# A change to a kernel

A Trainium2 kernel in raw Bass. Each change is traced through the code before it is run; then its result is given, and at the end why.

## The inputs

From the reference program:

~~~python
kernel_name = 'mk_metaformer_d2_conv_nhwc768_r2_d189d4'
~~~

The reference program's inputs, by name, type and shape:

~~~text
x: float32 [1, 32, 32, 384]
L0_conv_qkv_w: float32 [384, 1152]
L0_conv_qkv_b: float32 [1152]
L0_conv_proj_w: float32 [384, 384]
L0_conv_proj_b: float32 [384]
L0_conv_rel_pos_h: float32 [63, 32]
L0_conv_rel_pos_w: float32 [63, 32]
L0_ffn_Wr: float32 [384, 8]
L0_ffn_br: float32 [8]
L0_ffn_Wgu: float32 [8, 384, 768]
L0_ffn_bgu: float32 [8, 768]
L0_ffn_Wd: float32 [8, 384, 384]
L0_ffn_bd: float32 [8, 384]
L1_conv_w_qkv: float32 [640, 384]
L1_conv_w_out: float32 [384, 384]
L1_ffn_Wg_s: float32 [1, 384, 768]
L1_ffn_Wu_s: float32 [1, 384, 768]
L1_ffn_Wd_s: float32 [1, 768, 384]
L1_ffn_Wg_r: float32 [8, 384, 768]
L1_ffn_Wu_r: float32 [8, 384, 768]
L1_ffn_Wd_r: float32 [8, 768, 384]
L1_ffn_W_router: float32 [384, 8]
L1_ffn_expert_bias: float32 [8]
~~~

## The kernel

This version passes the check below. Parts that the changes do not touch are left out, as marked.

~~~python
from contextlib import ExitStack
import concourse.bass as bass
from concourse import mybir
F32 = mybir.dt.float32
F32R = mybir.dt.float32r
I32 = mybir.dt.int32
U32 = mybir.dt.uint32
ACT = mybir.ActivationFunctionType
ALU = mybir.AluOpType
AX = mybir.AxisListType
P = 128
GRID = 32
T = GRID * GRID
NT = T // P
C = 384
# ... lines 16 to 21 left out
HALF = T // BANK
WIN = 7
MASKED = -float(2 ** 100)
E = 8
TOP = 2
ALPHA, LIMIT = 1.702, 7.0
ROUTED_BLOCKS = (TOP * T + E * (P - 1)) // P
# ... lines 29 to 31 left out
        self.eng, self.sem, self.n, self.off = eng, sem, 0, None
    def value(self):
        return self.n if self.off is None else self.off + self.n
    def wait(self, ins):
        self.n += 1
        ins.then_inc(self.sem, 1)
        self.eng.wait_ge(self.sem, self.value())
# ... lines 39 to 47 left out
        self.layer, self.I, self.slots = layer, inner, slots
        self.IC = inner // P
        self.blocks = ROUTED_BLOCKS
        self.blocks_before = layer * ROUTED_BLOCKS
def build(nc, x, qkv_w, qk_b, v_b, proj_w, proj_b, rel_both, Wr0, br0, Wgu0, bgu0, Wd0, bd0,
          w_qkv1, w_out1, Wg_s, Wu_s, Wd_s, Wg_r, Wu_r, Wd_r, Wr1, br1, out):
    ctx = ExitStack()
    base = [nc.sbuf_base + (-nc.sbuf_base) % 64]
    top = [0]
    def sb(name, shape, dt=F32):
        size = 2 if dt == mybir.dt.bfloat16 else 4
        for n in shape[1:]:
            size *= n
        t = nc.alloc_sbuf_tensor_at(name, shape, dt, offset=base[0])
        base[0] += size + (-size) % 64
        top[0] = max(top[0], base[0])
        return t
    moes = [Moe(0, 384, 4), Moe(1, 768, 2)]
    with ctx:
        def sem(name):
            return ctx.enter_context(nc.semaphore(name))
        X = sb("X", [P, NT, C])
        lane = base[0]
        Xn = sb("Xn", [P, NT, C])
        expS = nc.alloc_sbuf_tensor_at("expS", [P, 4, 2 * BANK], F32, offset=lane)
        k_part0 = nc.alloc_sbuf_tensor_at("k_part0", [P, 2, 2, T], F32R, offset=lane)
        base[0] = lane + 4 * 4 * 2 * BANK
        XnT = sb("XnT", [P, KC, T])
        ident = sb("ident", [P, P])
        before = sb("before", [P, P])
# ... lines 78 to 88 left out
        iota_blk = sb("iota_blk", [P, 32])
# ... lines 90 to 93 left out
        top8i = sb("top8i", [P, NT, 8], U32)
        top_f = sb("top_f", [P, NT, 2])
        gap = sb("gap", [P, NT])
# ... lines 97 to 103 stand in the diff
        place = sb("place", [P, NT, E])
# ... lines 105 to 111 stand in the diff
        shared_base = base[0]
        qk_bias = sb("qk_bias", [P, 2 * KC])
# ... lines 114 to 118 left out
        rel_diff = nc.alloc_sbuf_tensor_at("rel_diff", [P, GRID, GRID, G], F32, offset=base[0])
# ... lines 120 to 127 left out
        def at(name, shape, offset, dt=F32):
            size = 4
            for n in shape[1:]:
                size *= n
            assert arena + offset + size <= nc.sbuf_usable_end, (name, arena + offset + size, nc.sbuf_usable_end)
            return nc.alloc_sbuf_tensor_at(name, shape, dt, offset=arena + offset)
        Q_HI, Q_LO, RH_HI, RH_LO, RW_HI, RW_LO = range(6)
        parts0 = at("parts0", [P, KC, 6, T], 0, F32R)
        PARTS = 4 * KC * 6 * T
# ... lines 137 to 143 stand in the diff
        Wproj = [at("Wproj0", [P, KC, C], PARTS + 3 * STACK)]
        sum_exp2 = at("sum_exp2", [P, BANK], PARTS + 3 * STACK + 4 * KC * C)
        weighted_exp2 = at("weighted_exp2", [P, BANK], PARTS + 3 * STACK + 4 * KC * C + 4 * BANK)
        exp_acc = at("exp_acc", [P, 2, G, BANK], 2 * PARTS // KC)
        expS2 = at("expS2", [P, 2, 2 * BANK], 2 * PARTS // KC + 4 * 2 * G * BANK)
        Wgu, Wd = [at("Wgu0", [P, 4, KC, 768], 0)], [at("Wd0", [P, 4, 3, C], 36864)]
        bgu = at("bgu", [P, 4, 768], 55296)
        bd = at("bd", [P, 4, C], 67584)
# ... lines 152 to 170 left out
        shared_gu = at("shared_gu", [P, KC, 2 * I1], 55296)
        shared_d = at("shared_d", [P, I1 // P, C], 73728)
# ... lines 173 to 183 left out
        xn_lo.append(at("xn_lo2", [P, T], 123904, F32R))
        base[0] = shared_base
        got = nc.alloc_sbuf_tensor_at("got", [P, 4, TOP, C], F32, offset=shared_base)
# ... lines 187 to 195 stand in the diff
        part_rows = nc.dram_tensor("part_rows", [KC, 6, P, T], F32, kind="Internal").ap()
        k_rows = nc.dram_tensor("k_rows", [KC, 2, P, T], F32, kind="Internal").ap()
# ... lines 198 to 216 left out
        xn_ready = sem("xn_ready")
# ... lines 218 to 246 left out
        sums_psum = sem("sums_psum")
        weighted_copied = sem("weighted_copied")
        sums_copied = sem("sums_copied")
        inverted = sem("inverted")
# ... lines 251 to 258 stand in the diff
        gap_ready = sem("gap_ready")
# ... lines 260 to 268 stand in the diff
        gu_hi_ready = sem("gu_hi_ready")
        gu_lo_ready = sem("gu_lo_ready")
        shared_psum = sem("shared_psum")
# ... lines 272 to 275 left out
        w_in = sem("w_in")
        xb_in = [sem(f"xb_in{n}") for n in range(4)]
        bT_psum = sem("bT_psum")
# ... lines 279 to 286 left out
        y_dve = sem("y_dve")
        y_stored = [sem("y_stored0"), sem("y_stored1")]
# ... lines 289 to 294 left out
        W_LOAD = [16 * 4, 16 * 3]
        W_BEFORE = [0, E * W_LOAD[0]]
# ... lines 297 to 335 left out
        def rel_views(kind, lo, a, bank):
            src = PS[:, bank, 0:4 * KC * GRID].rearrange("p (r c n) -> p c r n", r=4, c=KC)
# ... lines 338 to 341 left out
        PV_BEFORE = [0, KC * U[0]]
        TILES = G * NT // HALF
        BLOCKS = KC * HALF
# ... lines 345 to 348 left out
        TAIL_CUTS = 4
# ... lines 350 to 387 left out
        def normalised_before(hb):
            return (BLOCKS - 1 + TAIL_CUTS) * (hb // BLOCKS) + hb % BLOCKS
# ... lines 390 to 402 left out
        def all_blocks(eng, step):
            for b in range(FIRST):
                step(b, b % 4, 4)
            with eng.Fori(0, TURNS) as i:
                for n in range(4):
                    step(i * 4 + (FIRST + n), (FIRST + n) % 4, 4)
            for b in range(LAST, ROUTED_BLOCKS):
                step(b, b % 4, ROUTED_BLOCKS - 1 - b)
# ... lines 411 to 417 left out
        def _(sp):
# ... lines 419 to 428 left out
            sp.dma_start(v_bias[:, :], v_b.partition_broadcast(P)).then_inc(bias_in, 16)
            sp.dma_start(p_bias[:, :], proj_b.partition_broadcast(P)).then_inc(bias_in, 16)
# ... lines 431 to 439 stand in the diff
                placing[done.name] = placing.get(done.name, 0) + 1
            def place_heads(dst, rows, c, kind, done):
                order = "(g p) t -> p g t" if kind == "qk" else "(p g) t -> p g t"
                place(dst, rows.rearrange(order, g=G), done)
            def place_direct(dst, src, kind, done):
                for g in range(G):
                    rows = src[D * g:D * g + D] if kind == "qk" else src[g:P:G]
                    place(dst[:, g, :], rows.bitcast(F32), done)
            def place_same(dst, rows, done):
                place(dst, rows.rearrange("p (a t) -> p a t", a=1).broadcast_to([rows.shape[0], G, T]), done)
# ... lines 450 to 466 left out
                check(b, B_DMAS[0][c])
            def store_parts(c):
# ... lines 469 to 495 stand in the diff
            place_direct(QA[0][0][3 * D:P], q_part(0, 0, False), "qk", a_in[0])
            sp.wait_ge(job_dve, job_number(0, "k", 0))
# ... lines 498 to 521 left out
            sp.wait_ge(b_in[0], placed(B_DMAS, 0, 0))
            stack_from_rows(1)
            sp.wait_ge(v_psum, NT)
# ... lines 525 to 536 stand in the diff
                    place_direct(QA[1][s][lo:lo + D], q_part(1, c, False), "qk", a_in[s])
                place_direct(QB[1][s][0:D], q_part(1, c, True), "qk", b_in[s])
            for half in range(HALF):
                cols = slice(half * BANK, (half + 1) * BANK)
                done_a, done_b = (a_early, b_early) if half == 0 else (a_in[0], b_in[0])
                sp.wait_ge(job_dve, JOBS[0] + JOBS[1] // HALF * half + 2)
                for lo in (0, D * 3):
                    for g in range(G):
                        place(QA[1][0][lo:lo + D, g, cols], q_part(1, 0, False)[D * g:D * g + D, cols].bitcast(F32), done_a)
# ... lines 546 to 557 left out
            sp.wait_ge(v_psum, 2 * NT)
            sp.dma_start(Wproj[1][:, :, :], w_out1.rearrange("(k p) n -> p k n", p=P)).then_inc(wproj_in, 16)
            sp.wait_ge(score_psum, 2 * (PV_BEFORE[1] + U[1]))
# ... lines 561 to 567 stand in the diff
                sp.dma_start(out_view[:, t, :], X[:, t, :]).then_inc(out_done, 16)
            sp.wait_ge(out_done, 16 * NT)
        @block.gpsimd
        def _(pool):
            st = Steps(pool, pool_step)
            st.wait(pool.memset(ident[:, :], 0.0))
# ... lines 574 to 580 stand in the diff
            for g in range(G):
                rows = slice(D * g, D * g + D)
                st.wait(pool.tensor_scalar(relh_bd[rows, :, g], rel_t[rows, 0, :], REL_SCALE, None, ALU.mult))
                st.wait(pool.tensor_scalar(relw_bd[rows, :, g], rel_t[rows, 1, :], REL_SCALE, None, ALU.mult))
            window = bass.AP(relh_bd, 0, [[relh_bd[:, :, :].ap[0][0], P], [G, GRID], [G, GRID], [1, G]])
            first = relh_bd[:, 0:GRID, :].rearrange("p i (a g) -> p i a g", a=1).broadcast_to([P, GRID, GRID, G])
            st.wait(pool.tensor_tensor(rel_diff[:, :, :, :], window, first, ALU.subtract))
            pool.sem_inc(rel_ready, 1)
            st.wait(pool.memset(ones[:, :], 1.0))
            st.wait(pool.affine_select(out=before[:, :], in_=ones[:, :], compare_op=ALU.is_gt, fill=0.0,
                                       base=0, pattern=[[1, P]], channel_multiplier=-1))
            st.wait(pool.iota(iota_e[:, :], pattern=[[1, E]], base=0, channel_multiplier=0,
                              allow_small_or_imprecise_dtypes=True))
# ... lines 594 to 599 stand in the diff
            kc = key_const[:, :].rearrange("p (h w) -> p h w", w=GRID)
            st.wait(pool.memset(key_const[:, :], 0.0))
            st.wait(pool.affine_select(out=kc[D:2 * D], in_=kc[D:2 * D], compare_op=ALU.not_equal, fill=1.0,
                                       base=-(GRID - 1), pattern=[[1, GRID], [0, GRID]], channel_multiplier=1))
            st.wait(pool.affine_select(out=kc[2 * D:3 * D], in_=kc[2 * D:3 * D], compare_op=ALU.not_equal, fill=1.0,
                                       base=-(GRID - 1), pattern=[[0, GRID], [1, GRID]], channel_multiplier=1))
# ... lines 606 to 608 left out
            for lo, hi, start, slope in ((0, 3, 0, 0), (3, 28, 0, 1), (28, 32, 25, 0)):
                n = hi - lo
                for rows, by_row in ((slice(D, 2 * D), True), (slice(2 * D, 3 * D), False)):
                    view = mc[rows, lo:hi, :] if by_row else mc[rows, :, lo:hi]
                    pat = (lambda s: [[s, n], [0, GRID]]) if by_row else (lambda s: [[0, GRID], [s, n]])
                    st.wait(pool.affine_select(out=view, in_=view, compare_op=ALU.is_ge, fill=MASKED,
                                               base=GRID - 1 - start, pattern=pat(-slope), channel_multiplier=-1))
                    st.wait(pool.affine_select(out=view, in_=view, compare_op=ALU.is_ge, fill=MASKED,
                                               base=start + WIN - 1 - (GRID - 1), pattern=pat(slope),
                                               channel_multiplier=1))
            pool.sem_inc(pool_const, 1)
            for layer in range(2):
                if layer == 0:
                    pool.wait_ge(bias_in, 16 * 2)
                    pool.wait_ge(xn_ready, NT)
                    pool.tensor_tensor(X[:, :, :], X[:, :, :],
                                       p_bias[:, :].rearrange("p (a c) -> p a c", a=1).broadcast_to([P, NT, C]),
                                       ALU.add).then_inc(x_biased, 1)
                    for t in range(NT):
                        pool.wait_ge(v_copied, t + 1)
                        pool.tensor_tensor(V[:, t, :], V[:, t, :], v_bias[:, :], ALU.add).then_inc(v_biased, 1)
                if layer:
                    for half in range(HALF):
                        cols = slice(half * BANK, (half + 1) * BANK)
                        pool.wait_ge(job_dve, JOBS[0] + JOBS[1] // HALF * half + 1)
                        for dst, src in ((KS[1][0][0:D], k_part(1, 0, False)), (KS[1][0][3 * D:P], k_part(1, 0, True))):
                            for g in range(G):
                                pool.dma_start(dst[:, g, cols].bitcast(F32),
                                               src[D * g:D * g + D, cols].bitcast(F32)).then_inc(k_in[1] if half else k_early, 16)
                def accumulate(hb, v):
# ... lines 639 to 643 left out
                    if v == 1 and hb >= 2:
                        pool.wait_ge(sums_psum, hb - 1)
# ... lines 646 to 657 left out
                def normalise(hb, cuts):
# ... lines 659 to 661 left out
                    for i in range(cuts):
                        pool.wait_ge(inverted, normalised_before(hb) + i + 1)
                        at_half = hb % HALF * BANK + i * n
                        pool.tensor_tensor(attT[:, hb // HALF % KC, at_half:at_half + n], weighted[:, i * n:(i + 1) * n],
                                           sums[:, i * n:(i + 1) * n], ALU.mult).then_inc(normalised, 1)
                def accumulate_windows(hb, v):
# ... lines 668 to 673 left out
                    elif v == 0:
                        pool.wait_ge(sums_psum, hb - 1)
                    pool.wait_ge(exp_done, 2 * (PV_BEFORE[1] + number + 1))
                    for kind, lo, hi in additions(hb, v):
                        if kind == "copy":
                            pool.tensor_copy(acc[:, :, :, lo:hi], exps[:, :, :, lo:hi]).then_inc(summed_pool, 1)
                        else:
                            pool.wait_ge(summed_pool, added_through(hb, v - 1))
                            pool.tensor_tensor(acc[:, :, :, lo:hi], acc[:, :, :, lo:hi], exps[:, :, :, lo:hi],
                                               ALU.add).then_inc(summed_pool, 1)
                for hb in range(BLOCKS * layer, BLOCKS * (layer + 1)):
# ... lines 685 to 690 left out
                    if hb > BLOCKS * layer:
                        normalise(hb - 1, 1)
# ... lines 693 to 741 stand in the diff
                    if t >= 4 or layer:
                        pool.wait_ge(added, NT * layer + max(t - 3, 0))
                    for k in range(TOP):
                        pool.indirect_dma_start(
                            got[:, t % 4, k, :], None, ys[:, :],
                            bass.IndirectOffsetOnAxis(ap=row_i[:, k, t:t + 1], axis=0)).then_inc(got_in[t % 4], 16)
        @block.scalar
        def _(act):
# ... lines 750 to 766 left out
            for layer in range(2):
                if layer:
                    act.wait_ge(y_dve, ROUTED_BLOCKS)
# ... lines 770 to 775 left out
                for n, (kind, a, b) in enumerate(jobs(layer)):
# ... lines 777 to 796 left out
                    dst, src = rel_views(kind, False, a, bank)
                    act.activation(dst, src, ACT.Copy).then_inc(hi_act, 1)
                base = PV_BEFORE[layer]
# ... lines 800 to 926 left out
                def step(b, place, more):
                    par = place % 2
                    copy_hT(b, par)
                    if more >= 2:
                        copy_xT(b + 2, par)
                    if more >= 1:
                        gate(b + 1, 1 - par)
# ... lines 934 to 938 left out
        def _(dve):
            st = Steps(dve, dve_step)
            def normalise(n, half, eps):
                tiles = range(NT // 2 * half, NT // 2 * (half + 1))
                ts = slice(tiles[0], tiles[-1] + 1)
# ... lines 944 to 961 left out
            for layer in range(2):
# ... lines 963 to 970 left out
                for n, (kind, a, b) in enumerate(jobs(layer)):
# ... lines 972 to 981 left out
                    else:
                        dst, src = rel_views(kind, True, a, bank)
                        hi, _ = rel_views(kind, False, a, bank)
                        dve.tensor_tensor(dst, src, hi.bitcast(F32), ALU.subtract).then_inc(job_dve, 1)
                def maxima(hb, some):
                    for i in some:
# ... lines 988 to 991 left out
                        if hb == 0:
                            src, dst = PS[:, bank:bank + 2, :], nmax[:, c, NT * g + qt:NT * g + qt + 1]
                        elif layer == 0:
                            src, dst = PS[:, bank, :], nmax_part[:, i % HALF, g, qt % (NT // HALF):qt % (NT // HALF) + 1]
                        else:
                            src, dst = PS[:, bank, 0:hi - lo], nmax[:, c, NT * g + qt:NT * g + qt + 1]
# ... lines 998 to 1062 left out
                if layer:
                    for half in range(HALF):
                        cols = slice(half * BANK, (half + 1) * BANK)
                        for kc in range(KC):
                            dve.wait_ge(xn_hi_ready, KC * half + kc + 1)
                            dve.tensor_tensor(xn_lo[kc][:, cols], XnT[:, kc, cols], xn_hi[:, kc, cols].bitcast(F32),
                                              ALU.subtract).then_inc(xn_lo_ready, 1)
# ... lines 1070 to 1078 left out
                dve.tensor_tensor(gap[:, :], top8[:, :, 1], top8[:, :, 0], ALU.subtract).then_inc(gap_ready, 1)
# ... lines 1080 to 1085 left out
                dve.tensor_tensor(picked[:, :, :], chosen[:, 0], chosen[:, 1], ALU.add).then_inc(picked_ready, 1)
                dve.wait_ge(exp_gap, layer + 1)
                st.wait(dve.tensor_scalar(weight[:, 0, :], weight[:, 1, :], 1.0, None, ALU.add))
                st.wait(dve.reciprocal(weight[:, 0, :], weight[:, 0, :]))
                st.wait(dve.tensor_tensor(weight[:, 1, :], weight[:, 1, :], weight[:, 0, :], ALU.mult))
                def hidden_tile(n):
                    half, f = n // m.IC, n % m.IC
                    dve.wait_ge(shared_silu, n + 1)
                    dve.tensor_tensor(shared_hidT[:, f, half * BANK:(half + 1) * BANK], shared_gate[:, n % 2, :],
                                      PS[:, 2 * (n % 3) + 1, :], ALU.mult).then_inc(shared_hid, 1)
# ... lines 1096 to 1100 left out
                st.wait(dve.tensor_copy(tile_cum[0][:, :, :], count))
                for r, shift in enumerate((1, 2, 4)):
                    src, dst = tile_cum[r], tile_cum[r + 1]
                    dve.tensor_copy(dst[:, 0:shift], src[:, 0:shift])
                    st.wait(dve.tensor_tensor(dst[:, shift:], src[:, shift:], src[:, :NT - shift], ALU.add))
                st.wait(dve.tensor_tensor(over[:, :, :], tile_cum[3][:, NT - 1, :].rearrange("p (e a) -> p e a", a=1).broadcast_to([P, E, 8]),
                                          thresholds[:, :].rearrange("p (a k) -> p a k", a=1).broadcast_to([P, E, 8]), ALU.is_gt))
                st.wait(dve.tensor_reduce(blk_cum[0][:, :], over[:, :, :], axis=AX.X, op=ALU.add))
                for r, shift in enumerate((1, 2, 4)):
                    src, dst = blk_cum[r], blk_cum[r + 1]
                    dve.tensor_copy(dst[:, 0:shift], src[:, 0:shift])
                    st.wait(dve.tensor_tensor(dst[:, shift:], src[:, shift:], src[:, :E - shift], ALU.add))
                if layer:
                    hidden_tile(1)
                st.wait(dve.tensor_tensor(start_row[:, :], blk_cum[3][:, :], blk_cum[0][:, :], ALU.subtract))
                st.wait(dve.tensor_scalar(start_row[:, :], start_row[:, :], float(P), None, ALU.mult))
                st.wait(dve.tensor_tensor(place[:, :, :], tile_cum[3][:, :, :], tile_cum[0][:, :, :], ALU.subtract))
                st.wait(dve.tensor_tensor(place[:, :, :], place[:, :, :], rank, ALU.add))
                st.wait(dve.tensor_tensor(place[:, :, :], place[:, :, :],
                                          start_row[:, :].rearrange("p (a e) -> p a e", a=1).broadcast_to([P, NT, E]), ALU.add))
                for k in range(TOP):
# ... lines 1122 to 1128 stand in the diff
                st.wait(dve.tensor_tensor(blk_ge[:, 0:nr], iota_blk[:, 0:nr].rearrange("p (b a) -> p b a", a=1).broadcast_to([P, nr, E]),
                                          blk_cum[3][:, :].rearrange("p (a e) -> p a e", a=1).broadcast_to([P, nr, E]), ALU.is_ge))
                st.wait(dve.tensor_reduce(ord_f[:, 0:nr], blk_ge[:, 0:nr], axis=AX.X, op=ALU.add))
                st.wait(dve.tensor_scalar(ord_f[:, 0:nr], ord_f[:, 0:nr], float(E - 1), None, ALU.min))
# ... lines 1133 to 1141 stand in the diff
                    if not (isinstance(b, int) and b < 2):
                        dve.wait_ge(y_psum, b + (o - 1))
                    dve.tensor_copy(hidT[layer][:, par, 3:6].rearrange("p k n -> p (k n)"),
                                    PS[:, 3 * par + 1, 0:3 * P]).then_inc(hT_copied, 1)
                def hidden(b, par):
                    I = m.I
                    if layer:
# ... lines 1149 to 1151 left out
                        dve.tensor_tensor(hid[layer][:, par, 0:I], gated[layer][:, par, 0:I], flat(3 * par, 3)[:, I:2 * I],
                                          ALU.mult).then_inc(hid_done, 1)
# ... lines 1154 to 1157 left out
                    dve.wait_ge(w_in, (q + 1) * W_LOAD[layer])
                    st.wait(dve.tensor_tensor(pre[:, par, 0:2 * I], flat(3 * par, 2)[:, 0:2 * I],
                                              bgu[:, bass.ds(s, 1), :].rearrange("p a n -> p (a n)"), ALU.add))
                    st.wait(dve.tensor_scalar(pre[:, par, 0:I], pre[:, par, 0:I], LIMIT, None, ALU.min))
                    dve.tensor_scalar(pre[:, par, I:2 * I], pre[:, par, I:2 * I], LIMIT, -LIMIT, ALU.min, ALU.max).then_inc(pre_dve, 1)
# ... lines 1163 to 1165 left out
                    st.wait(dve.tensor_tensor(gated[layer][:, par, I:2 * I], gated[layer][:, par, 0:I], pre[:, par, 0:I], ALU.mult))
                    dve.scalar_tensor_tensor(hid[layer][:, par, 0:I], pre[:, par, I:2 * I], 1.0, gated[layer][:, par, I:2 * I],
                                             ALU.add, ALU.mult).then_inc(hid_done, 1)
                def stored_before(b, par):
                    return b * 8 + (layer * 16 * ((m.blocks + 1 - par) // 2) - 8 * par)
                def copy_y(b, par):
# ... lines 1172 to 1174 left out
                    if layer or not (isinstance(b, int) and b < 2):
                        dve.wait_ge(y_stored[par], stored_before(b, par))
                    if layer:
                        dve.tensor_copy(yb[:, par, :], PS[:, 7, 0:C]).then_inc(y_dve, 1)
                    else:
                        dve.tensor_tensor(yb[:, par, :], PS[:, 7, 0:C],
                                          bd[:, bass.ds(q % m.slots, 1), :].rearrange("p a n -> p (a n)"), ALU.add).then_inc(y_dve, 1)
                def step(b, place, more):
                    par = place % 2
                    if layer:
                        copy_hT(b, par)
                    if more >= 1:
                        hidden(b + 1, 1 - par)
                    copy_y(b, par)
# ... lines 1189 to 1200 left out
                for t in range(NT):
                    if layer:
                        dve.wait_ge(shared_y, t + 1)
                        dve.tensor_tensor(X[:, t, :], X[:, t, :], PS[:, 3 + t % 3, 0:C], ALU.add).then_inc(shared_added, 1)
# ... lines 1205 to 1215 left out
        def _(pe):
# ... lines 1217 to 1220 left out
            def run_jobs(layer, first, end):
                pe.wait_ge(wq_in[layer], 16)
                for n, (kind, a, b) in list(enumerate(jobs(layer)))[first:end]:
# ... lines 1224 to 1235 left out
                    else:
# ... lines 1237 to 1239 left out
                        for r in range(4):
# ... lines 1241 to 1243 left out
                            table = rel_diff[:, i] if kind == "relh" else relw_bd[:, i:i + GRID, :]
# ... lines 1245 to 1269 left out
            for layer in range(2):
# ... lines 1271 to 1428 left out
                for t in range(NT):
                    pe.wait_ge(normalised, (BLOCKS - 1 + TAIL_CUTS) * layer + (BLOCKS - 1 if t < NT // HALF else BLOCKS + t - NT // HALF))
# ... lines 1431 to 1436 left out
                m = moes[layer]
# ... lines 1438 to 1442 left out
                def ranks():
                    pe.wait_ge(picked_ready, layer + 1)
# ... lines 1445 to 1453 stand in the diff
                        cols = slice(half * BANK, (half + 1) * BANK)
                        pe.wait_ge(xn_lo_ready, KC * (half + 1))
# ... lines 1456 to 1458 left out
                        for up in range(2):
                            hidden = slice(up * m.I + f * P, up * m.I + (f + 1) * P)
                            products = [(w[:, kc, hidden], rows[:, cols]) for kc in range(KC) for w, rows in
                                        ((gu_hi, xn_hi[:, kc]), (gu_hi, xn_lo[kc]), (gu_lo, xn_hi[:, kc]))]
                            for i, (w, rows) in enumerate(products):
                                last = pe.matmul(PS[:, 2 * (n % 3) + up, :], w, rows, start=i == 0, stop=i == len(products) - 1)
# ... lines 1465 to 1470 stand in the diff
                    pe.wait_ge(xb_in[place], b * 4 + (16 + 16 * before_layer - 4 * place))
                    if not (isinstance(b, int) and b == 0):
                        pe.wait_ge(bT_act, b + o)
                    for kc in range(KC):
                        last = pe.transpose(PS[:, 6, kc * P:(kc + 1) * P], xb[:, place, kc * P:(kc + 1) * P], ident[:, :])
                    last.then_inc(bT_psum, 1)
                starts = list(range(0, 2 * m.I, BANK))
                def gate_up(b, par, columns):
                    q = pe.value_load(ord_i[layer][0:1, bass.ds(b, 1)], min_val=0, max_val=E - 1)
                    if columns[0] == 0:
                        pe.wait_ge(bT_act, b + (o + 1))
                        pe.wait_ge(w_in, (q + 1) * W_LOAD[layer] + W_BEFORE[layer])
# ... lines 1483 to 1497 left out
                def down(b, par):
                    per = 2 if layer else 1
                    q = pe.value_load(ord_i[layer][0:1, bass.ds(b, 1)], min_val=0, max_val=E - 1)
                    pe.wait_ge(hT_copied, b * per + (per + layer * ROUTED_BLOCKS))
                    if not (isinstance(b, int) and b == 0):
                        pe.wait_ge(y_dve, b + o)
# ... lines 1504 to 1508 left out
                def step(b, place, more):
                    par = place % 2
                    if more >= 1:
                        gate_up(b + 1, 1 - par, starts[:-1])
                    transpose_h(b, par)
                    if more >= 2:
                        transpose_x(b + 2, (place + 2) % 4)
                    if more >= 1:
                        gate_up(b + 1, 1 - par, starts[-1:])
                    down(b, par)
# ... lines 1519 to 1521 left out
                if layer:
                    pe.wait_ge(shared_hid, HALF * m.IC)
# ... lines 1524 to 1560 left out
~~~

## The check

Each version is built for the chip and then run in the instruction-level simulator with its race detector on. The run must end, and the outputs must be finite and agree with the reference within bounds. A version can fail by a data race, a semaphore race, a deadlock, NaN or inf, wrong values, a read of memory that it has not written, or a refusal by the build. The simulator fills memory that was never written with NaN and refuses most reads of bytes that still belong to an earlier tile.

## Change 1, to the kernel above

~~~diff
--- before.py
+++ after.py
@@ -97,7 +97,8 @@
         weight = sb("weight", [P, 2, NT])
         chosen = sb("chosen", [P, 2, NT, E])
         picked = sb("picked", [P, NT, E])
-        tile_cum = [sb(f"tile_cum{i}", [P, NT, E]) for i in range(4)]
+        tile_cum = [sb(f"tile_cum{i}", [P, NT, E]) for i in range(3)]
+        tile_cum.append(tile_cum[1])
         blk_cum = [sb(f"blk_cum{i}", [P, E]) for i in range(4)]
         over = sb("over", [P, E, 8])
         start_row = sb("start_row", [P, E])
@@ -105,7 +106,11 @@
         place_k = sb("place_k", [P, 2, NT, E])
         row_f = sb("row_f", [P, 2, NT])
         row_i = sb("row_i", [P, 2, NT], I32)
-        blk_ge = sb("blk_ge", [P, 32, E])
+        blk_ge = sb("blk_ge", [P, ROUTED_BLOCKS, E])
+        row_low = sb("row_low", [P, TOP, NT])
+        row_high = sb("row_high", [P, TOP, NT])
+        token = sb("token", [P, NT])
+        index = [sb(f"index{n}", [P, 32], I32) for n in range(2)]
         ord_f = sb("ord_f", [P, 32])
         ord_i = [sb(f"ord_i{n}", [P, 32], I32) for n in range(2)]
         end_i = [sb(f"end_i{n}", [P, 16], I32) for n in range(2)]
@@ -137,7 +142,6 @@
         QA = [[at("QA00", [P, G, T], PARTS, F32R), at("QA01", [P, G, T], 0, F32R)]]
         KS = [[at("KS00", [P, G, T], PARTS + STACK, F32R), at("KS01", [P, G, T], STACK, F32R)]]
         QB = [[at("QB00", [P, G, T], PARTS + 2 * STACK, F32R), at("QB01", [P, G, T], 2 * STACK, F32R)]]
-        zero_src = at("zero_src", [P, C], PARTS)
         q32 = at("q32", [P, KC, T], PARTS + 2 * STACK)
         key_const = at("key_const", [P, T], PARTS + 2 * STACK + 4 * KC * T)
         Wqkv = [at("Wqkv0", [P, KC, 3 * C], PARTS + 3 * STACK)]
@@ -187,9 +191,12 @@
         xb = sb("xb", [P, 4, C])
         xbT = sb("xbT", [P, 2, KC, P])
         yb = sb("yb", [P, 2, C])
+        low_hot = sb("low_hot", [P, TOP * NT, P])
+        high_hot = sb("high_hot", [P, TOP * NT, ROUTED_BLOCKS])
+        iota_low = sb("iota_low", [P, P])
         assert base[0] <= arena, (base[0], arena)
         PS = ctx.enter_context(nc.psum_tensor("PS", [P, 8, BANK], F32))
-        xs = nc.dram_tensor("block_rows_in", [ROUTED_BLOCKS * P, C], F32, kind="Internal").ap()
+        xn_rows = [nc.dram_tensor(f"xn_rows{n}", [T, C], F32, kind="Internal").ap() for n in range(2)]
         ys = nc.dram_tensor("block_rows_out", [ROUTED_BLOCKS * P, C], F32, kind="Internal").ap()
         key_rows = [nc.dram_tensor(f"key_rows{n}", [2 * D, T], F32, kind="Internal").ap() for n in range(2)]
         mask_rows = nc.dram_tensor("mask_rows", [2 * D, T], F32, kind="Internal").ap()
@@ -251,8 +258,11 @@
         normalised = sem("normalised")
         proj_psum = sem("proj_psum")
         proj_dve = sem("proj_dve")
-        xs_zeroed = sem("xs_zeroed")
-        zero_ready = sem("zero_ready")
+        low_ready = sem("low_ready")
+        hot_ready = sem("hot_ready")
+        table_psum = sem("table_psum")
+        index_ready = sem("index_ready")
+        xn_stored = sem("xn_stored")
         logits_psum = sem("logits_psum")
         logits_act = sem("logits_act")
         route_psum = sem("route_psum")
@@ -260,9 +270,7 @@
         exp_gap = sem("exp_gap")
         picked_ready = sem("picked_ready")
         rank_psum = sem("rank_psum")
-        rows_ready = sem("rows_ready")
         tables_ready = sem("tables_ready")
-        scattered = sem("scattered")
         shared_in = sem("shared_in")
         xn_hi_ready = sem("xn_hi_ready")
         xn_lo_ready = sem("xn_lo_ready")
@@ -431,9 +439,6 @@
             for la, (w, b) in enumerate(((Wr0, br0), (Wr1, br1))):
                 sp.dma_start(router_w[:, la], w.rearrange("(k p) e -> p k e", p=P)).then_inc(const_in, 16)
                 sp.dma_start(router_b[0:E, la:la + 1], b.rearrange("(e a) -> e a", a=1)).then_inc(const_in, 16)
-            sp.wait_ge(zero_ready, 1)
-            sp.dma_start(xs.rearrange("(b p) c -> p b c", p=P),
-                         zero_src[:, :].rearrange("p (a c) -> p a c", a=1).broadcast_to([P, ROUTED_BLOCKS, C])).then_inc(xs_zeroed, 16)
             placing = {}
             def place(dst, src, done):
                 sp.dma_start(dst.bitcast(F32), src).then_inc(done, 16)
@@ -469,27 +474,39 @@
                 sp.dma_start(part_rows[c].rearrange("n p t -> p n t"), parts0[:, c].bitcast(F32)).then_inc(parts_stored, 16)
             def store_k(c):
                 sp.dma_start(k_rows[c].rearrange("n p t -> p n t"), k_part0[:, c % 2].bitcast(F32)).then_inc(k_stored, 16)
-            def routed(layer):
+            def load_weights(m, gate_up, down, dst_gu, dst_d, done):
+                for n, src in enumerate(gate_up):
+                    width = 2 * m.I // len(gate_up)
+                    sp.dma_start(dst_gu[:, :, n * width:(n + 1) * width],
+                                 src.rearrange("(k p) n -> p k n", p=P)).then_inc(done, 16)
+                sp.dma_start(dst_d, down.rearrange("(k p) n -> p k n", p=P)).then_inc(done, 16)
+            def expert(layer, e, slot):
+                one = lambda w: w[bass.ds(e, 1)].rearrange("a k n -> (a k) n")
+                gate_up, down = ([Wg_r, Wu_r], Wd_r) if layer else ([Wgu0], Wd0)
+                load_weights(moes[layer], [one(w) for w in gate_up], one(down), Wgu[layer][:, slot], Wd[layer][:, slot], w_in)
+                if layer == 0:
+                    sp.dma_start(bgu[:, slot, :], bgu0[bass.ds(e, 1)].rearrange("a n -> (a n)").partition_broadcast(P)).then_inc(w_in, 16)
+                    sp.dma_start(bd[:, slot, :], bd0[bass.ds(e, 1)].rearrange("a n -> (a n)").partition_broadcast(P)).then_inc(w_in, 16)
+            def arrived(layer, q):
+                sp.wait_ge(w_in, W_BEFORE[layer] + q * W_LOAD[layer])
+            def store_rows(layer, half):
+                ts = slice(NT // HALF * half, NT // HALF * (half + 1))
+                sp.wait_ge(xn_ready, NT * (2 * layer + 1) + ts.stop)
+                sp.dma_start(xn_rows[layer].rearrange("(t p) c -> p t c", p=P)[:, ts, :], Xn[:, ts, :]).then_inc(xn_stored, 16)
+            def later_experts(layer):
                 m = moes[layer]
-                def load(b, place):
-                    sp.dma_start(xb[:, place, :], xs[bass.ds(b * P, P), :]).then_inc(xb_in[place], 16)
-                def step(b, place, more):
-                    if more >= 4:
-                        sp.wait_ge(bT_psum, b + (m.blocks_before + 1))
-                        load(b + 4, place)
-                    sp.wait_ge(y_dve, b + (m.blocks_before + 1))
-                    sp.dma_start(ys[bass.ds(b * P, P), :], yb[:, place % 2, :]).then_inc(y_stored[place % 2], 16)
-                sp.wait_ge(scattered, 16 * TOP * NT * (layer + 1))
-                for b in range(4):
-                    load(b, b)
-                all_blocks(sp, step)
+                sp.wait_ge(tables_ready, layer + 1)
+                for q in range(m.slots, E):
+                    done = sp.value_load(end_i[layer][0:1, q:q + 1], min_val=1, max_val=m.blocks)
+                    arrived(layer, q)
+                    sp.wait_ge(y_dve, done + m.blocks_before)
+                    expert(layer, q, q % m.slots)
             sp.wait_ge(pool_const, 2)
             sp.dma_start(key_rows[1][:, :], key_const[D:3 * D, :]).then_inc(const_stored, 16)
             sp.dma_start(key_rows[0][1:2 * D, :], key_const[D + 1:3 * D, :]).then_inc(const_stored, 16)
             sp.dma_start(key_rows[0][0:1, :].rearrange("p (a n) -> p a n", n=P),
                          ones[D:D + 1, :].rearrange("p (a n) -> p a n", a=1).broadcast_to([1, T // P, P])).then_inc(const_stored, 16)
             sp.wait_ge(const_stored, 16 * 3)
-            sp.wait_ge(xs_zeroed, 16)
             place_same(KS[0][0][D:3 * D], key_rows[0], a_in[0])
             sp.wait_ge(job_dve, job_number(0, "q", 0))
             place_direct(QA[0][0][0:D], q_part(0, 0, False), "qk", a_in[0])
@@ -525,12 +542,21 @@
             sp.dma_start(Wproj[0][:, :, :], proj_w.rearrange("(k p) n -> p k n", p=P)).then_inc(wproj_in, 16)
             sp.wait_ge(score_psum, 2 * U[0])
             stack_from_rows(2)
+            sp.wait_ge(sums_psum, BLOCKS)
+            expert(0, 0, 0)
+            store_rows(0, 0)
+            arrived(0, 1)
+            expert(0, 1, 1)
+            store_rows(0, 1)
+            for q in (2, 3):
+                arrived(0, q)
+                expert(0, q, q)
             sp.wait_ge(const_stored, 16 * 4)
-            sp.wait_ge(proj_dve, NT)
+            sp.wait_ge(y_dve, 1)
             sp.dma_start(Wqkv[1][:, :, :], w_qkv1.rearrange("(k p) n -> p k n", p=P)).then_inc(wq_in[1], 16)
             place_same(KS[1][0][D:3 * D], key_rows[1], fixed_in)
             place_same(QA[1][0][D:3 * D], mask_rows, fixed_in)
-            routed(0)
+            later_experts(0)
             def stack_direct(c):
                 s = c % 2
                 for lo in (0, D * 3):
@@ -561,7 +587,15 @@
             stack_direct(2)
             check(a_in[0], A_DMAS[1][2])
             check(b_in[0], B_DMAS[1][2])
-            routed(1)
+            sp.wait_ge(sums_psum, 2 * BLOCKS)
+            load_weights(moes[1], [Wg_s, Wu_s], Wd_s, shared_gu[:, :, :], shared_d[:, :, :], shared_in)
+            expert(1, 0, 0)
+            store_rows(1, 0)
+            store_rows(1, 1)
+            arrived(1, 1)
+            sp.wait_ge(shared_psum, HALF * moes[1].IC)
+            expert(1, 1, 1)
+            later_experts(1)
             out_view = out.rearrange("(t p) c -> p t c", p=P)
             for t in range(NT):
                 sp.wait_ge(added, NT + t + 1)
@@ -574,7 +608,6 @@
             st.wait(pool.affine_select(out=ident[:, :], in_=ident[:, :], compare_op=ALU.not_equal, fill=1.0,
                                        base=0, pattern=[[-1, P]], channel_multiplier=1))
             pool.sem_inc(ident_ready, 1)
-            pool.memset(zero_src[:, :], 0.0).then_inc(zero_ready, 1)
             st.wait(pool.memset(relh_bd[:, :, :], 0.0))
             st.wait(pool.memset(relw_bd[:, :, :], 0.0))
             pool.wait_ge(rel_in, 16 * G)
@@ -594,6 +627,8 @@
             st.wait(pool.iota(iota_blk[:, :], pattern=[[1, 32]], base=0, channel_multiplier=0,
                               allow_small_or_imprecise_dtypes=True))
             st.wait(pool.iota(thresholds[:, :], pattern=[[P, 8]], base=0, channel_multiplier=0,
+                              allow_small_or_imprecise_dtypes=True))
+            st.wait(pool.iota(token[:, :], pattern=[[P, NT]], base=0, channel_multiplier=1,
                               allow_small_or_imprecise_dtypes=True))
             st.wait(pool.memset(thresholds[:, 0:1], -1.0))
             pool.sem_inc(pool_const, 1)
@@ -693,49 +728,28 @@
                 normalise(BLOCKS * (layer + 1) - 1, TAIL_CUTS)
                 m = moes[layer]
                 pool.wait_ge(sums_psum, BLOCKS * (layer + 1))
-                def load_weights(gate_up, down, dst_gu, dst_d, done):
-                    for n, src in enumerate(gate_up):
-                        width = 2 * m.I // len(gate_up)
-                        pool.dma_start(dst_gu[:, :, n * width:(n + 1) * width],
-                                       src.rearrange("(k p) n -> p k n", p=P)).then_inc(done, 16)
-                    pool.dma_start(dst_d, down.rearrange("(k p) n -> p k n", p=P)).then_inc(done, 16)
-                def expert(e, slot):
-                    one = lambda w: w[bass.ds(e, 1)].rearrange("a k n -> (a k) n")
-                    gate_up, down = ([Wg_r, Wu_r], Wd_r) if layer else ([Wgu0], Wd0)
-                    load_weights([one(w) for w in gate_up], one(down), Wgu[layer][:, slot], Wd[layer][:, slot], w_in)
-                    if layer == 0:
-                        pool.dma_start(bgu[:, slot, :], bgu0[bass.ds(e, 1)].rearrange("a n -> (a n)").partition_broadcast(P)).then_inc(w_in, 16)
-                        pool.dma_start(bd[:, slot, :], bd0[bass.ds(e, 1)].rearrange("a n -> (a n)").partition_broadcast(P)).then_inc(w_in, 16)
-                if layer:
-                    load_weights([Wg_s, Wu_s], Wd_s, shared_gu[:, :, :], shared_d[:, :, :], shared_in)
-                early = 1 if layer else m.slots
-                for q in range(early):
-                    if q:
-                        pool.wait_ge(w_in, W_BEFORE[layer] + q * W_LOAD[layer])
-                    expert(q, q)
+                pool.wait_ge(normalised, normalised_before(BLOCKS * (layer + 1) - 1) + TAIL_CUTS)
+                pool.iota(iota_low[:, :], pattern=[[1, P]], base=0, channel_multiplier=0,
+                          allow_small_or_imprecise_dtypes=True).then_inc(low_ready, 1)
                 if layer:
                     for f in range(m.IC):
                         pool.wait_ge(gu_hi_ready, f + 1)
                         pool.tensor_tensor(chunk_of(gu_lo, f), chunk_of(shared_gu, f), chunk_of(gu_hi, f).bitcast(F32),
                                            ALU.subtract).then_inc(gu_lo_ready, 1)
-                pool.wait_ge(rows_ready, layer + 1)
-                if layer == 0:
-                    pool.wait_ge(xs_zeroed, 16)
-                for k in range(TOP):
-                    for t in range(NT):
-                        pool.indirect_dma_start(
-                            xs[:, :], bass.IndirectOffsetOnAxis(ap=row_i[:, k, t:t + 1], axis=0),
-                            Xn[:, t, :], None).then_inc(scattered, 16)
-                for q in range(early, m.slots):
-                    pool.wait_ge(w_in, W_BEFORE[layer] + q * W_LOAD[layer])
-                    pool.wait_ge(shared_psum, HALF * m.IC)
-                    expert(q, q)
-                pool.wait_ge(tables_ready, layer + 1)
-                with pool.Fori(m.slots, E) as q:
-                    done = pool.value_load(end_i[layer][0:1, bass.ds(q, 1)], min_val=1, max_val=m.blocks)
-                    pool.wait_ge(w_in, (q * W_LOAD[layer] + W_BEFORE[layer]))
-                    pool.wait_ge(y_dve, done + m.blocks_before)
-                    expert(q, q % m.slots)
+                def load(b):
+                    pool.indirect_dma_start(
+                        xb[:, b % 4, :], None, xn_rows[layer][:, :],
+                        bass.IndirectOffsetOnAxis(ap=index[layer][:, b:b + 1], axis=0)).then_inc(xb_in[b % 4], 16)
+                pool.wait_ge(xn_stored, 16 * HALF * (layer + 1))
+                pool.wait_ge(index_ready, layer + 1)
+                for b in range(4):
+                    load(b)
+                for b in range(m.blocks):
+                    if b + 4 < m.blocks:
+                        pool.wait_ge(bT_psum, m.blocks_before + b + 1)
+                        load(b + 4)
+                    pool.wait_ge(y_dve, m.blocks_before + b + 1)
+                    pool.dma_start(ys[b * P:(b + 1) * P, :], yb[:, b % 2, :]).then_inc(y_stored[b % 2], 16)
                 for par in range(2):
                     pool.wait_ge(y_stored[par], 16 * (layer + 1) * ((m.blocks + 1 - par) // 2))
                 for t in range(NT):
@@ -1122,7 +1136,26 @@
                     last = dve.tensor_tensor(place_k[:, k], place[:, :, :], chosen[:, k], ALU.mult)
                 st.wait(last)
                 st.wait(dve.tensor_reduce(row_f[:, :, :], place_k[:, :, :, :], axis=AX.X, op=ALU.add))
-                dve.tensor_copy(row_i[:, :, :], row_f[:, :, :]).then_inc(rows_ready, 1)
+                dve.tensor_copy(row_i[:, :, :], row_f[:, :, :])
+                pairs = TOP * NT
+                st.wait(dve.tensor_scalar(row_high[:, :, :], row_f[:, :, :], 1.0 / P, (P - 1.0) / (2 * P), ALU.mult, ALU.subtract))
+                st.wait(dve.tensor_scalar(row_high[:, :, :], row_high[:, :, :], float(3 * 2 ** 22), None, ALU.add))
+                st.wait(dve.tensor_scalar(row_high[:, :, :], row_high[:, :, :], float(3 * 2 ** 22), None, ALU.subtract))
+                st.wait(dve.scalar_tensor_tensor(row_low[:, :, :], row_high[:, :, :], -float(P), row_f[:, :, :], ALU.mult, ALU.add))
+                st.wait(dve.tensor_tensor(high_hot[:, :, :],
+                                          iota_blk[:, 0:ROUTED_BLOCKS].rearrange("p (a b) -> p a b", a=1).broadcast_to([P, pairs, ROUTED_BLOCKS]),
+                                          row_high[:, :, :].rearrange("p k (t a) -> p (k t) a", a=1).broadcast_to([P, pairs, ROUTED_BLOCKS]), ALU.is_equal))
+                for k in range(TOP):
+                    last = dve.tensor_tensor(high_hot[:, NT * k:NT * (k + 1), :], high_hot[:, NT * k:NT * (k + 1), :],
+                                             token[:, :].rearrange("p (t a) -> p t a", a=1).broadcast_to([P, NT, ROUTED_BLOCKS]), ALU.mult)
+                st.wait(last)
+                dve.wait_ge(low_ready, layer + 1)
+                for n in range(0, pairs, 4):
+                    k, t = n // NT, n % NT
+                    dve.tensor_tensor(low_hot[:, n:n + 4, :],
+                                      iota_low[:, :].rearrange("p (a r) -> p a r", a=1).broadcast_to([P, 4, P]),
+                                      row_low[:, k, t:t + 4].rearrange("p (t a) -> p t a", a=1).broadcast_to([P, 4, P]),
+                                      ALU.is_equal).then_inc(hot_ready, 1)
                 if layer:
                     hidden_tile(2)
                 nr = ROUTED_BLOCKS
@@ -1133,9 +1166,14 @@
                 dve.tensor_copy(end_i[layer][:, m.slots:E], blk_cum[3][:, 0:E - m.slots])
                 st.wait(dve.tensor_copy(ord_i[layer][:, 0:nr], ord_f[:, 0:nr]))
                 dve.sem_inc(tables_ready, 1)
+                if layer:
+                    hidden_tile(3)
+                    hidden_tile(4)
+                dve.wait_ge(table_psum, layer + 1)
+                dve.tensor_copy(index[layer][:, 0:nr], PS[:, 7, 2 * P:2 * P + nr]).then_inc(index_ready, 1)
                 o = m.blocks_before
                 if layer:
-                    for n in range(3, HALF * m.IC):
+                    for n in range(5, HALF * m.IC):
                         hidden_tile(n)
                 def copy_hT(b, par):
                     dve.wait_ge(hT_psum, b + (o + 1))
@@ -1445,9 +1483,18 @@
                     pk = picked[:, :, :].rearrange("p t e -> p (t e)")
                     pe.matmul(PS[:, 7, 0:NT * E], before[:, :], pk, start=True, stop=True)
                     pe.matmul(PS[:, 7, NT * E:2 * NT * E], ones[:, :], pk, start=True, stop=True).then_inc(rank_psum, 1)
+                def table():
+                    pairs = TOP * NT
+                    for n in range(pairs):
+                        if n % 4 == 0:
+                            pe.wait_ge(hot_ready, pairs // 4 * layer + n // 4 + 1)
+                        last = pe.matmul(PS[:, 7, 2 * P:2 * P + m.blocks], low_hot[:, n, :], high_hot[:, n, :],
+                                         start=n == 0, stop=n == pairs - 1)
+                    last.then_inc(table_psum, 1)
                 o = m.blocks_before
                 if layer == 0:
                     ranks()
+                    table()
                 else:
                     for n in range(HALF * m.IC):
                         half, f = n // m.IC, n % m.IC
@@ -1465,6 +1512,8 @@
                         last.then_inc(shared_psum, 1)
                         if n == 1:
                             ranks()
+                        if n == 6:
+                            table()
                 pe.wait_ge(tables_ready, layer + 1)
                 def transpose_x(b, place):
                     before_layer = layer * ((m.blocks + 3 - place) // 4)
~~~

### Trace

1. Hunks in order.
- `tile_cum`: three buffers, and index 3 aliases index 1.
- `blk_ge` shrinks to 23 rows (ROUTED_BLOCKS = 3064//128 = 23); `row_low`, `row_high`, `token`, `index` are added.
- `zero_src` and its memset go.
- `low_hot`, `high_hot`, `iota_low` are added after `yb`; `xs` becomes two `xn_rows`.
- Semaphores: four removed, five added.
- SP loses the zeroing and the block loads and stores; it gains the weight loads and `store_rows`.
- Pool loses the scatter and weights; it gains the `iota_low` write, block gathers and `ys` stores, and an earlier `token` iota.
- DVE builds one-hots and copies `index` out of bank 7; hidden tiles 3 and 4 move.
- PE gains `table()`: bank 7, columns 256 to 278.

2. Does the `tile_cum` alias destroy live data? r=0 goes 0→1, r=1 goes 1→2, r=2 goes 2→1. Round 2 writes buffer 1 after `st.wait` on round 1's tensor_tensor, the last reader. Round 1's plain copy precedes that instruction on DVE, a strict FIFO queue in the Trainium skill's TensorE page. Afterwards only [3] and [0] are read. The alias holds.

3. Is the row split exact? row 0: -0.49609375, plus 12582912 rounds to 12582912, giving 0. Row 127: 0.9921875-0.49609375 = 0.49609375, giving 0. Row 128 gives 1; row 2943 gives 22.496, so 22. At 3·2^22 the fp32 spacing is 1, and each stage is a separate fp32 write with `st.wait`. `row_low` = -128·high + row, in 0..127. All operands are SBUF fp32 from partition 0.

4. One-hots. `high_hot` views have shape [128,16,23]; `"p k (t a) -> p (k t) a"` puts pair n at k=n//8, t=n%8, which matches `row_low[:, k, t:t+4]` for n=0,4,8,12. The multiply by `token` is in place over k=0 rows 0..7 and k=1 rows 8..15, followed by `st.wait(last)`, and later `hot_ready` increments lie behind it. `token` = 128t+p; its iota precedes `pool.sem_inc(pool_const, 1)`, the same increment that follows `iota_blk` and `thresholds`. DVE's wait for it is left out.

5. The matmul: lhsT [128,128], rhs [128,23], out[m,b] = the token at row 128b+m. Each used row receives one nonzero term; padding rows receive 0. So every index lies in 0..1023, and padding blocks gather token 0, which is finite data. Only n=0 starts the group. `hot_ready` waits are 1,2,3,4 in layer 0 and 5..8 in layer 1, against four increments per layer. The counts agree.

6. Bank 7: can `table()` collide with DVE reading `rank` or `count`? Those reads finish before `place`, which precedes `row_f` and every `hot_ready` increment. Clearing the bank's bits at n=0 harms nothing, as the rank groups have stopped. DVE reads `PS[:, 7, 256:279]` after `table_psum`. The next bank 7 write printed is `down(0)`, which needs block 0 gathered, and that needs `index_ready`. Layer 1's later shared products use banks 0..5. No collision appears.

7. Can layer 1 lock up? PE's table comes after n=6. Products rotate through three bank pairs, so n=6 would reuse n=3's; the exact wait is left out. DVE runs `hidden_tile(2)` after the hots, then 3 and 4, and only then waits for `table_psum`. Needing tile 3 is met, and tile 4 is met since PE issued n=4 already. Then tiles 5..11 follow, and `shared_psum` can reach 12. `low_ready` depends on Pool's `normalised` wait, `normalised_before(5)+4` = 5+4 = 9 in layer 0 and 18 in layer 1; TAIL_CUTS are issued by that same Pool beforehand. No cycle.

8. Pool's block loop. First: gathers 0..3. b=0: `bT_psum`≥1, gather 4, `y_dve`≥1, store 0. b=18: gather 22. b=22: store only. PE at step b transposes block b+2, gathered by then (up to b+4 is issued). DVE's `copy_y(2)` needs `y_stored[0]`≥16, which is store 0. Totals are 12 and 11 stores, the same as the final waits. Only one transfer is in flight per `xb_in`, because the next waits on the transpose that itself waited for the former; likewise per `y_stored`. Layer 1 offsets use `blocks_before`=23. Sound.

9. Gather source. `store_rows` waits `xn_ready` 12, 16 and then 28, 32; with one increment per tile (the increment is left out; the passing wait at NT fits) these are the second normalisations. Two stores give 32, and Pool waits `16 * HALF * (layer + 1)`: the full sum. The Trainium skill's DMA page says only the full count means all data landed. `xn_rows` maps "(t p)", agreeing with `token`. The gather has the form of the existing `got` gather.

10. `row_i`'s copy lost its increment. Pool reads `row_i` after `index_ready` and the `y_stored` waits; the copy is followed on DVE by several completed `st.wait` instructions before `index_ready` fires. FIFO completion covers it.

11. Weights on SP. `expert(0,0,0)` writes arena 0..9215, 36864..41471, 55296..58367, 67584..69119. `exp_acc` is 49152..65535 (G=4) and `expS2` is 65536..73727, so these overlap. Their readers feed the matmuls counted by `sums_psum`≥6, the gate Pool also used. `weighted_exp2` and `sum_exp2` lie at 127488 upward, so dropping the wait behind Pool's normalise does not expose them. Layer 1's slots are left out, but `shared_gu` to `shared_d` end at 82944.
 Waits: `arrived(0,1)` = 64, `arrived(1,1)` = 512+48 = 560; each batch completes before the next begins within a layer. Reuse waits `y_dve` ≥ `end_i`, as the Pool loop did. `expert(1,1,1)` still waits for 12 shared products.

12. Does SP stall itself? `y_dve`≥1 before `Wqkv[1]` comes after four experts are issued; block 0 needs only the stores, gathers and early weights. SP no longer stores `ys`, so its waits inside `later_experts` block nothing that DVE needs, besides weights. After `later_experts(0)` SP can run ahead, but the printed layer 1 placements wait on `job_dve`.

13. Overlay writes. `iota_low`, `low_hot`, `high_hot` lie in the reused area after `yb`, over early buffers. Pool writes `iota_low` only after all normalising completes. DVE writes `high_hot` without `low_ready`, but routing follows projection, whose last tile waits `normalised` 9 (or 18). Whether `iota_low` covers something PE still reads during projection depends on left-out lines. Their size is 8192+1472→1472+512, about 10 KiB; the limit `arena` cannot be formed.

14. Removals: `zero_ready`, `xs_zeroed`, `rows_ready` and `scattered` go with every printed wait. HWDGE on SP cannot cast; printed weight tiles are F32, while layer 1's routed tiles are left out.

15. Weighing: no printed line yields a fault. The riskiest new access is DVE's read of bank 7 at 256..278 beside PE's writes; `dve.wait_ge(table_psum, layer + 1)` and the gather chain behind `index_ready` close it. Residual doubt sits in the hidden overlay layout. The forecast is a pass.

Verdict before the run: it passes the check (chance of passing: 77 in 100).

### Result

The version passed the check. It also gave the right result on a Trainium2 chip.

## Why change 1 passed

A near version failed with a data race:

~~~text
RaceCondition: Single-core race (core 0)
WRITE(iota_low_171) without proper synchronization with prior op READ(weighted_exp_111) which is Pool instruction #131, but this WRITE is only synchronized with Pool instructions through #130.
Prior Instruction I-889 :  PL TensorTensor wait:S[inverted]>=5 out=[dt.float32@XnT_53_set+2048:[[3072, 128], [1, 512]]] in=[dt.float32@weighted_exp_111_set:[[512, 128], [1, 512]], dt.float32@sum_exp_110_set:[[512, 128], [1, 512]]] op=AluOpType.mult  update:S[normalised]++1
Current Instruction I-900 :  PL Iota wait:S[sums_psum]>=6 out=[dt.float32@iota_low_171_set:[[128, 128], [1, 128]]] pattern=[[1, 128]] base=0 channel_multiplier=0  update:S[low_ready]++1
~~~

From that version to this one:

~~~diff
--- before.py
+++ after.py
@@ -729,4 +729,5 @@
                 m = moes[layer]
                 pool.wait_ge(sums_psum, BLOCKS * (layer + 1))
+                pool.wait_ge(normalised, normalised_before(BLOCKS * (layer + 1) - 1) + TAIL_CUTS)
                 pool.iota(iota_low[:, :], pattern=[[1, P]], base=0, channel_multiplier=0,
                           allow_small_or_imprecise_dtypes=True).then_inc(low_ready, 1)
@@ -1139,6 +1140,6 @@
                 pairs = TOP * NT
                 st.wait(dve.tensor_scalar(row_high[:, :, :], row_f[:, :, :], 1.0 / P, (P - 1.0) / (2 * P), ALU.mult, ALU.subtract))
-                st.wait(dve.tensor_scalar(row_high[:, :, :], row_high[:, :, :], float(2 ** 23), None, ALU.add))
-                st.wait(dve.tensor_scalar(row_high[:, :, :], row_high[:, :, :], float(2 ** 23), None, ALU.subtract))
+                st.wait(dve.tensor_scalar(row_high[:, :, :], row_high[:, :, :], float(3 * 2 ** 22), None, ALU.add))
+                st.wait(dve.tensor_scalar(row_high[:, :, :], row_high[:, :, :], float(3 * 2 ** 22), None, ALU.subtract))
                 st.wait(dve.scalar_tensor_tensor(row_low[:, :, :], row_high[:, :, :], -float(P), row_f[:, :, :], ALU.mult, ALU.add))
                 st.wait(dve.tensor_tensor(high_hot[:, :, :],
~~~

The easiest place to break was Pool's write of `iota_low`, which reuses the bytes of `weighted_exp`. This version puts `pool.wait_ge(normalised, normalised_before(BLOCKS * (layer + 1) - 1) + TAIL_CUTS)` before the iota. With BLOCKS = 6 and TAIL_CUTS = 4 the wait is 5+4 = 9 in layer 0 and 14+4 = 18 in layer 1. These are all the increments of the normalising multiplies.

The near version lacks that wait. Its I-900 carries only `S[sums_psum]>=6`, which does not count Pool's multiplies. I-889 waits `S[inverted]>=5`: `normalise(4, 1)`, Pool instruction #131, still reading `weighted_exp`. The message says the write is synchronised only through #130.

The deciding rule comes from the message: the checker wants a wait even between two Pool instructions. The Trainium skill's GPSIMD page says consecutive Pool instructions are no barrier between cores, and names the hazard for a different core. Here both instructions span 128 partitions, so each core meets its own 16. The page's hazard therefore does not cover this pair, and the message is stricter. Harm of the near version on a chip: not run.

This version also gave the right result on a chip.

The trace in hindsight. The forecast was right. Step 13 decided it: "only after all normalising completes" is true, by the waits at 9 and 18 that step 7 computed. It did not name `weighted_exp`, and step 15 ranked bank 7 above this write.

One step is false. Step 5, "Each used row receives one nonzero term": token 0's two rows receive zero, which is still the right index.

Step 12, "block 0 needs only the stores, gathers and early weights", holds for any routing: `pool.memset(thresholds[:, 0:1], -1.0)` makes the first comparison in `over` true for every expert, so each has at least one block and block 0 is expert 0's.

Steps 4, 6, 7, 9, 11, 13 and 14 touched left-out lines. The pass settles the overlay and space doubts of step 13.

To carry over. When a Pool write is placed over a buffer that an earlier Pool instruction reads, check that a wait or an explicit drain before it covers that reader's completion; a semaphore raised by another engine that had not itself waited for the reader may not cover it.
